# A change to a kernel

A Trainium2 kernel in raw Bass. Each change is traced through the code before it is run; then its result is given, and at the end why.

## The inputs

From the reference program:

~~~python
kernel_name = 'mk_cond_resid_d2_seqx_r8_23d0c1'
~~~

The reference program's inputs, by name, type and shape:

~~~text
x: float32 [2, 512, 128]
cond_256: float32 [2, 32]
L0_cond_rms_w: float32 [128]
L0_cond_wg_W: float32 [128, 8]
L0_cond_wg_b: float32 [8]
L0_cond_gg_W: float32 [32, 8]
L0_cond_gg_b: float32 [8]
L0_cond_W1: float32 [8, 128, 256]
L0_cond_b1: float32 [8, 256]
L0_cond_W2: float32 [8, 256, 256]
L0_cond_b2: float32 [8, 256]
L0_cond_W3: float32 [8, 256, 128]
L0_cond_b3: float32 [8, 128]
L1_cond_q_right: float32 [4, 32]
L1_cond_spectral_gate: float32 [1, 1, 1, 32]
~~~

## The kernel

This version passes the check below.

~~~python
from contextlib import ExitStack
import numpy as np
import concourse.bass as bass
from concourse import mybir
F32 = mybir.dt.float32
F32R = mybir.dt.float32r
ACT = mybir.ActivationFunctionType
ALU = mybir.AluOpType
AX = mybir.AxisListType
P = 128
B, S, H = 2, 512, 128
E, M, G = 8, 256, 32
MC = M // P
TB = S // P
T = B * TB
QC = 4
QD = H // QC
UNITS = E * B
STACK = (0, 32, 64)
RMS_EPS = 1e-6
NORM_EPS = 1e-8
BELOW_ALL = -3.0e38
W1_AT = 0
W2_AT = [M, 2 * M]
W3_AT = [3 * M, 3 * M + H]
W_COLS = 3 * M + MC * H
W_HALF = W_COLS // 2
SMALL = {}
_at = 0
for _name, _width in (("rms_w", 1), ("wg_W", E), ("q_right", QC), ("q_left", 2), ("gate", 1), ("rank", E),
                      ("right_sign", QC), ("left_sign", QC * QC), ("channel", QD), ("ident", P)):
    SMALL[_name] = (_at, _at + _width)
    _at += _width
SMALL_COLS = _at
def moe_rotate(nc, x, x_t, small, gate_rows, weights, biases, b3, out):
    cw_dram = nc.dram_tensor("cw_dram", [E, T * P], F32, kind="Internal").ap()
    ctx = ExitStack()
    with ctx:
        def sb(name, shape, dt=F32):
            return ctx.enter_context(nc.sbuf_tensor(name, shape, dt))
        def pb(name):
            return ctx.enter_context(nc.psum_tensor(name, [P, 512], F32))
        def sem(name):
            return ctx.enter_context(nc.semaphore(name))
        xT = sb("xT", [P, B, S])
        x_hi = sb("x_hi", [P, B, S], F32R)
        x_lo = sb("x_lo", [P, B, S], F32R)
        x_tok = sb("x_tok", [P, T, H])
        x_sq = sb("x_sq", [P, T, H])
        ident_r = sb("ident_r", [P, P], F32R)
        sm = sb("sm", [P, SMALL_COLS])
        gr = sb("gr", [G + 2, B + E])
        b3_raw = sb("b3_raw", [P, H])
        b3_parts = sb("b3_parts", [P, H], F32R)
        cw_raw = sb("cw_raw", [P, T * P])
        cw_parts = sb("cw_parts", [P, T * P], F32R)
        w_raw = [sb(f"w_raw{i}", [P, W_COLS]) for i in range(2)]
        w_hi = [sb(f"w_hi{i}", [P, W_COLS], F32R) for i in range(2)]
        w_lo = [sb(f"w_lo{i}", [P, W_COLS], F32R) for i in range(2)]
        bias = [sb(f"bias{i}", [P, 2 * MC]) for i in range(2)]
        cw_all = [sb(f"cw_all{i}", [P, T * P]) for i in range(2)]
        h1 = sb("h1", [P, MC, S])
        h1_hi = [sb(f"h1_hi{b}", [P, MC, S], F32R) for b in range(B)]
        h1_lo = [sb(f"h1_lo{b}", [P, MC, S], F32R) for b in range(B)]
        z2 = sb("z2", [P, MC, S])
        h2_hi = [sb(f"h2_hi{b}", [P, MC, S], F32R) for b in range(B)]
        h2_lo = [sb(f"h2_lo{b}", [P, MC, S], F32R) for b in range(B)]
        x1T = sb("x1T", [P, B, S])
        out_sb = sb("out_sb", [P, B, S])
        minus_half = sb("minus_half", [P, T])
        wg_s = sb("wg_s", [P, E])
        ssq = sb("ssq", [P, T])
        ms = sb("ms", [P, T])
        rinv = sb("rinv", [P, T])
        logit = sb("logit", [P, T, E])
        top = sb("top", [P, T])
        below = sb("below", [P, T, E])
        prob = sb("prob", [P, T, E])
        key = sb("key", [P, T, E])
        best = sb("best", [P, T])
        first = sb("first", [P, T, E])
        rest = sb("rest", [P, T, E])
        second = sb("second", [P, T, E])
        total = sb("total", [P, T])
        scale = sb("scale", [P, T])
        cw = sb("cw", [P, E, T])
        cw_rows = sb("cw_rows", [E * T, P])
        q_sq = sb("q_sq", [P, QC + 2])
        q_pair = sb("q_pair", [P, 3])
        q_sum = sb("q_sum", [P, 2])
        q_norm = sb("q_norm", [P, 2])
        q_scale = sb("q_scale", [P, 1])
        right = sb("right", [P, QC])
        turned = sb("turned", [P, QC, QC])
        turned2 = sb("turned2", [P, QC, 2])
        turned1 = sb("turned1", [P, QC])
        part_a = sb("part_a", [P, QC])
        part_b = sb("part_b", [P, QC])
        coef = sb("coef", [P, QC])
        rot = sb("rot", [P, QC, QD])
        mix = sb("mix", [P, P])
        ps1 = [pb(f"ps1_{c}") for c in range(MC)]
        ps2 = [[pb(f"ps2_{b}_{m}") for m in range(MC)] for b in range(B)]
        acc = [pb(f"acc{b}") for b in range(B)]
        gate_ps = acc[0][:, 0:T * E].rearrange("p (t e) -> p t e", e=E)
        gbias_ps = acc[0][:, T * E:T * E + B * E]
        cwT_ps = acc[1][0:E * T, 0:P]
        fin = [ps1[0], ps1[1], ps2[0][0], ps2[0][1]]
        def small_at(name):
            a, z = SMALL[name]
            return sm[:, a:z]
        rank_bc = small_at("rank").unsqueeze(1).to_broadcast([P, T, E])
        ident = small_at("ident")
        x_in = [sem(f"x_in{b}") for b in range(B)]
        x_tok_in = sem("x_tok_in")
        raw_half_in = sem("raw_half_in")
        cw_half_in = sem("cw_half_in")
        small_in = sem("small_in")
        gr_in = sem("gr_in")
        b3_in = sem("b3_in")
        raw_in = [sem(f"raw_in{i}") for i in range(2)]
        bias_in = [sem(f"bias_in{i}") for i in range(2)]
        cw_in = [sem(f"cw_in{i}") for i in range(2)]
        cw_out = sem("cw_out")
        cw_raw_in = sem("cw_raw_in")
        bias3_done = sem("bias3_done")
        out_done = sem("out_done")
        x_sq_done = sem("x_sq_done")
        ssq_done = sem("ssq_done")
        ident_done = sem("ident_done")
        zeroed = sem("zeroed")
        x_hi_done = sem("x_hi_done")
        x_lo_done = sem("x_lo_done")
        wg_ready = sem("wg_ready")
        gate_done = sem("gate_done")
        ms_done = sem("ms_done")
        rinv_done = sem("rinv_done")
        below_done = sem("below_done")
        prob_done = sem("prob_done")
        cw_done = sem("cw_done")
        cwT_done = sem("cwT_done")
        cw_rows_done = sem("cw_rows_done")
        w_hi_done = sem("w_hi_done")
        w_lo_done = sem("w_lo_done")
        l1_done = sem("l1_done")
        h1_act = sem("h1_act")
        h1_lo_done = sem("h1_lo_done")
        l2_done = sem("l2_done")
        z2_done = sem("z2_done")
        h2_hi_done = sem("h2_hi_done")
        h2_lo_done = sem("h2_lo_done")
        l3_done = sem("l3_done")
        mix_done = sem("mix_done")
        x1_done = sem("x1_done")
        fin_done = sem("fin_done")
        out_ready = sem("out_ready")
        dve_order = sem("dve_order")
        pool_order = sem("pool_order")
        block = ctx.enter_context(nc.Block())
        LOOPS = 3
        def unit(k, s):
            return 4 * k + s, 2 * k + s // 2, (s // 2) % 2, s % 2
        @block.sync
        def _(sp):
            sp.dma_start(sm[:, :], small).then_inc(small_in, 16)
            sp.dma_start(xT[:, 0, :], x_t[:, 0, :]).then_inc(x_in[0], 16)
            sp.dma_start(xT[:, 1, :], x_t[:, 1, :]).then_inc(x_in[1], 16)
            sp.dma_start(w_raw[0][:, W_HALF:], weights[0, :, W_HALF:]).then_inc(raw_in[0], 16)
            for e in range(2):
                sp.dma_start(bias[e][:, :], biases[e]).then_inc(bias_in[e], 16)
            sp.dma_start(w_raw[1][:, :], weights[1]).then_inc(raw_in[1], 16)
            sp.wait_ge(zeroed, 2)
            for row in STACK:
                sp.dma_start(b3_raw[row:row + E, :], b3).then_inc(b3_in, 16)
            sp.wait_ge(cw_rows_done, 1)
            sp.dma_start(cw_dram.rearrange("e (t p) -> (e t) p", p=P), cw_rows[:, :]).then_inc(cw_out, 16)
            sp.wait_ge(cw_out, 16)
            sp.dma_start(cw_all[0][:, 0:S], cw_dram[0:1, 0:S].to_broadcast([P, S])).then_inc(cw_half_in, 16)
            sp.dma_start(cw_all[0][:, S:], cw_dram[0:1, S:].to_broadcast([P, S])).then_inc(cw_in[0], 16)
            sp.dma_start(cw_all[1][:, :], cw_dram[1:2, :].to_broadcast([P, T * P])).then_inc(cw_in[1], 16)
            for row in STACK:
                sp.dma_start(cw_raw[row:row + E, :], cw_dram).then_inc(cw_raw_in, 16)
            with sp.Fori(0, E // 2 - 1) as k:
                for i in range(2):
                    e = 2 * k + i
                    sp.wait_ge(w_lo_done, 2 * e + 2)
                    sp.dma_start(w_raw[i][:, :], weights[bass.ds(e + 2, 1), :, :].rearrange("a p c -> (a p) c")).then_inc(raw_in[i], 16)
                    sp.wait_ge(z2_done, 2 * MC * (e + 1))
                    sp.dma_start(cw_all[i][:, :], cw_dram[bass.ds(e + 2, 1), :].to_broadcast([P, T * P])).then_inc(cw_in[i], 16)
                    sp.dma_start(bias[i][:, :], biases[bass.ds(e + 2, 1), :, :].rearrange("a p c -> (a p) c")).then_inc(bias_in[i], 16)
            for b in range(B):
                rows = out[b].rearrange("(t p) h -> p t h", p=P)
                for h in range(2):
                    t = slice(h * TB // 2, (h + 1) * TB // 2)
                    sp.wait_ge(out_ready, 2 * b + h + 1)
                    sp.dma_start(rows[:, t, :], out_sb[:, b, :].rearrange("p (t h) -> p t h", h=H)[:, t, :]).then_inc(out_done, 16)
            sp.wait_ge(out_done, 16 * 2 * B)
        @block.gpsimd
        def _(pool):
            count = [0]
            def then(ins):
                ins.then_inc(pool_order, 1)
                count[0] += 1
                pool.wait_ge(pool_order, count[0])
            tt = nc.gpsimd.tensor_tensor
            then(nc.gpsimd.memset(minus_half[:, :], -0.5))
            nc.gpsimd.memset(b3_raw[:, :], 0.0).then_inc(zeroed, 1)
            nc.gpsimd.memset(cw_raw[:, :], 0.0).then_inc(zeroed, 1)
            pool.wait_ge(small_in, 16)
            nc.gpsimd.tensor_scalar(wg_s[:, :], small_at("wg_W"), small_at("rms_w"), 1.0, ALU.mult, ALU.mult).then_inc(wg_ready, 1)
            nc.gpsimd.tensor_copy(ident_r[:, :], ident).then_inc(ident_done, 1)
            pool.wait_ge(ms_done, 1)
            tt(rinv[:, :], ms[:, :], minus_half[:, :], ALU.pow).then_inc(rinv_done, 1)
            qr, ql = small_at("q_right"), small_at("q_left")
            tt(q_sq[:, 0:QC], qr, qr, ALU.mult)
            then(tt(q_sq[:, QC:QC + 2], ql, ql, ALU.mult))
            then(tt(q_pair[:, :], q_sq[:, 0:QC + 2:2], q_sq[:, 1:QC + 2:2], ALU.add))
            tt(q_sum[:, 0:1], q_pair[:, 0:1], q_pair[:, 1:2], ALU.add)
            then(nc.gpsimd.tensor_copy(q_sum[:, 1:2], q_pair[:, 2:3]))
            then(nc.gpsimd.tensor_scalar(q_sum[:, :], q_sum[:, :], NORM_EPS, 1.0, ALU.add, ALU.mult))
            then(tt(q_norm[:, :], q_sum[:, :], minus_half[:, 0:2], ALU.pow))
            then(tt(q_scale[:, :], q_norm[:, 0:1], q_norm[:, 1:2], ALU.mult))
            then(tt(q_scale[:, :], q_scale[:, :], small_at("gate"), ALU.mult))
            then(tt(right[:, :], qr, small_at("right_sign"), ALU.mult))
            then(tt(turned[:, :, :], small_at("left_sign").rearrange("p (i k) -> p i k", k=QC),
                    right[:, :].unsqueeze(1).to_broadcast([P, QC, QC]), ALU.mult))
            then(tt(turned2[:, :, :], turned[:, :, 0:2], turned[:, :, 2:4], ALU.add))
            then(tt(turned1[:, :], turned2[:, :, 0], turned2[:, :, 1], ALU.add))
            nc.gpsimd.tensor_scalar(part_a[:, :], right[:, :], ql[:, 0:1], q_scale[:, 0:1], ALU.mult, ALU.mult)
            then(nc.gpsimd.tensor_scalar(part_b[:, :], turned1[:, :], ql[:, 1:2], q_scale[:, 0:1], ALU.mult, ALU.mult))
            then(tt(coef[:, :], part_a[:, :], part_b[:, :], ALU.add))
            then(tt(rot[:, :, :], small_at("channel").unsqueeze(1).to_broadcast([P, QC, QD]),
                    coef[:, :].unsqueeze(2).to_broadcast([P, QC, QD]), ALU.mult))
            tt(mix[:, :], rot[:, :, :].rearrange("p i d -> p (i d)"), ident, ALU.add).then_inc(mix_done, 1)
            lo_b3, lo_cw = slice(STACK[1], STACK[1] + E), slice(STACK[2], STACK[2] + E)
            pool.wait_ge(b3_in, 16 * len(STACK))
            then(nc.gpsimd.tensor_copy(b3_parts[:, :], b3_raw[:, :]))
            tt(b3_parts[lo_b3, :], b3_raw[lo_b3, :], b3_parts[lo_b3, :].bitcast(F32), ALU.subtract).then_inc(bias3_done, 1)
            pool.wait_ge(cw_raw_in, 16 * len(STACK))
            for b in range(B):
                cols = slice(b * S, (b + 1) * S)
                pool.wait_ge(bias3_done, b + 1)
                then(nc.gpsimd.tensor_copy(cw_parts[:, cols], cw_raw[:, cols]))
                tt(cw_parts[lo_cw, cols], cw_raw[lo_cw, cols], cw_parts[lo_cw, cols].bitcast(F32), ALU.subtract).then_inc(bias3_done, 1)
        @block.scalar
        def _(act):
            fn = nc.scalar.activation
            def split_hi(k, s, half):
                _, e, i, _ = unit(k, s)
                cols = slice(half * W_HALF, (half + 1) * W_HALF)
                if half == 0 and s == 0:
                    act.wait_ge(raw_half_in, 16)
                else:
                    act.wait_ge(raw_in[i], 16 * (k + s // 4 + 1))
                if half == 0 and s >= 4:
                    act.wait_ge(l2_done, MC * B * (e - 1))
                if half == 1 and s >= 2:
                    act.wait_ge(l1_done, MC * B * e + 1)
                fn(w_hi[i][:, cols], w_raw[i][:, cols], ACT.Copy).then_inc(w_hi_done, 1)
            def layer1_out(k, s):
                u, e, i, b = unit(k, s)
                if s % 2 == 0:
                    act.wait_ge(bias_in[i], 16 * (k + s // 4 + 1))
                for c in range(MC):
                    act.wait_ge(l1_done, MC * u + c + 1)
                    if s >= 1:
                        act.wait_ge(h1_lo_done, MC * (u - 1) + c + 1)
                    fn(h1[:, c, :], ps1[c][:, :], ACT.Relu, bias=bias[i][:, c:c + 1]).then_inc(h1_act, 1)
                    if s >= 2:
                        act.wait_ge(l2_done, MC * (u - 1))
                    fn(h1_hi[b][:, c, :], ps1[c][:, :], ACT.Relu, bias=bias[i][:, c:c + 1]).then_inc(h1_act, 1)
            def layer2_out(k, s):
                u, e, i, b = unit(k, s)
                if s >= 2:
                    act.wait_ge(l3_done, u - 1)
                for m in range(MC):
                    act.wait_ge(z2_done, MC * u + m + 1)
                    fn(h2_hi[b][:, m, :], z2[:, m, :], ACT.Relu).then_inc(h2_hi_done, 1)
            def step(k, s):
                split = not (isinstance(k, int) and 4 * k + s + 2 >= UNITS)
                if split and s % 2 == 0:
                    split_hi(k, s + 2, 0)
                if not (isinstance(k, int) and 4 * k + s + 1 >= UNITS):
                    layer1_out(k, s + 1)
                if split and s % 2 == 1:
                    split_hi(k, s + 1, 1)
                layer2_out(k, s)
            act.dma_start(x_tok[:, :, :], x.rearrange("b (t p) h -> p (b t) h", p=P)).then_inc(x_tok_in, 16)
            act.dma_start(gr[:, :], gate_rows).then_inc(gr_in, 16)
            act.dma_start(w_raw[0][:, 0:W_HALF], weights[0, :, 0:W_HALF]).then_inc(raw_half_in, 16)
            act.wait_ge(x_tok_in, 16)
            for b in range(B):
                fn(x_sq[:, b * TB:(b + 1) * TB, :], x_tok[:, b * TB:(b + 1) * TB, :], ACT.Square).then_inc(x_sq_done, 1)
            act.wait_ge(x_in[0], 16)
            fn(x_hi[:, 0, :], xT[:, 0, :], ACT.Copy).then_inc(x_hi_done, 1)
            split_hi(0, 0, 0)
            act.wait_ge(x_in[1], 16)
            fn(x_hi[:, 1, :], xT[:, 1, :], ACT.Copy).then_inc(x_hi_done, 1)
            split_hi(0, 0, 1)
            act.wait_ge(below_done, 1)
            fn(prob[:, :, :], below[:, :, :], ACT.Exp).then_inc(prob_done, 1)
            layer1_out(0, 0)
            act.wait_ge(cwT_done, 1)
            fn(cw_rows[:, :], cwT_ps, ACT.Copy).then_inc(cw_rows_done, 1)
            step(0, 0)
            with act.Fori(0, LOOPS) as k:
                for s in range(1, 5):
                    step(k, s)
            for s in range(1, 4):
                step(LOOPS, s)
            act.wait_ge(l3_done, UNITS - 1)
            fn(x1T[:, 0, :], acc[0][:, :], ACT.Copy).then_inc(x1_done, 2)
            act.wait_ge(l3_done, UNITS)
            for h in range(2):
                cols = slice(h * S // 2, (h + 1) * S // 2)
                fn(x1T[:, 1, cols], acc[1][:, cols], ACT.Copy).then_inc(x1_done, 1)
            for b in range(B):
                for h in range(2):
                    cols = slice(h * S // 2, (h + 1) * S // 2)
                    act.wait_ge(fin_done, 2 * b + h + 1)
                    fn(out_sb[:, b, cols], fin[2 * b + h][:, 0:S // 2], ACT.Copy).then_inc(out_ready, 1)
        @block.vector
        def _(dve):
            count = [0]
            def then(ins):
                ins.then_inc(dve_order, 1)
                count[0] += 1
                dve.wait_ge(dve_order, count[0])
            tt, stt = nc.vector.tensor_tensor, nc.vector.scalar_tensor_tensor
            def bc(row):
                return row[:, :].unsqueeze(2).to_broadcast([P, T, E])
            def x_low(b):
                dve.wait_ge(x_hi_done, b + 1)
                tt(x_lo[:, b, :], xT[:, b, :], x_hi[:, b, :].bitcast(F32), ALU.subtract).then_inc(x_lo_done, 1)
            def split_lo(k, s, half):
                _, e, i, _ = unit(k, s)
                cols = slice(half * W_HALF, (half + 1) * W_HALF)
                dve.wait_ge(w_hi_done, 2 * e + half + 1)
                tt(w_lo[i][:, cols], w_raw[i][:, cols], w_hi[i][:, cols].bitcast(F32), ALU.subtract).then_inc(w_lo_done, 1)
            def layer1_low(k, s, c):
                u, e, i, b = unit(k, s)
                dve.wait_ge(h1_act, 2 * (MC * u + c + 1))
                tt(h1_lo[b][:, c, :], h1[:, c, :], h1_hi[b][:, c, :].bitcast(F32), ALU.subtract).then_inc(h1_lo_done, 1)
            def layer2_scale(k, s, m):
                u, e, i, b = unit(k, s)
                if m == 0:
                    if s % 2 == 0:
                        dve.wait_ge(bias_in[i], 16 * (k + s // 4 + 1))
                    if s == 0:
                        dve.wait_ge(cw_half_in, 16)
                    else:
                        dve.wait_ge(cw_in[i], 16 * (k + s // 4 + 1))
                dve.wait_ge(l2_done, MC * u + m + 1)
                if s >= 1:
                    dve.wait_ge(h2_lo_done, MC * u)
                stt(z2[:, m, :], ps2[b][m][:, :], bias[i][:, MC + m:MC + m + 1], cw_all[i][:, b * S:(b + 1) * S],
                    ALU.add, ALU.mult).then_inc(z2_done, 1)
            def layer2_low(k, s, m, n):
                u, e, i, b = unit(k, s)
                dve.wait_ge(h2_hi_done, MC * u + m + n)
                stt(h2_lo[b][:, m:m + n, :], z2[:, m:m + n, :], 0.0, h2_hi[b][:, m:m + n, :].bitcast(F32),
                    ALU.max, ALU.subtract).then_inc(h2_lo_done, n)
            def step(k, s):
                for c in range(MC):
                    if not (isinstance(k, int) and 4 * k + s + 1 >= UNITS):
                        layer1_low(k, s + 1, c)
                    layer2_scale(k, s, c)
                if not (isinstance(k, int) and 4 * k + s + 2 >= UNITS):
                    split_lo(k, (s // 2 + 1) * 2, s % 2)
                layer2_low(k, s, 0, MC)
            for b in range(B):
                dve.wait_ge(x_sq_done, b + 1)
                nc.vector.tensor_reduce(ssq[:, b * TB:(b + 1) * TB], x_sq[:, b * TB:(b + 1) * TB, :], AX.X, ALU.add).then_inc(ssq_done, 1)
            dve.wait_ge(ssq_done, B)
            nc.vector.tensor_scalar(ms[:, :], ssq[:, :], 1.0 / H, RMS_EPS, ALU.mult, ALU.add).then_inc(ms_done, 1)
            x_low(0)
            split_lo(0, 0, 0)
            x_low(1)
            dve.wait_ge(gate_done, 1)
            dve.wait_ge(rinv_done, 1)
            then(tt(logit[:, :, :], gate_ps, bc(rinv), ALU.mult))
            l4 = logit[:, :, :].rearrange("p (b t) e -> p b t e", b=B)
            then(tt(l4, l4, gbias_ps.rearrange("p (b e) -> p b e", b=B).unsqueeze(2).to_broadcast([P, B, TB, E]), ALU.add))
            then(nc.vector.tensor_reduce(top[:, :], logit[:, :, :], AX.X, ALU.max))
            tt(below[:, :, :], logit[:, :, :], bc(top), ALU.subtract).then_inc(below_done, 1)
            dve.wait_ge(below_done, 1)
            then(stt(key[:, :, :], below[:, :, :], 0.0, rank_bc, ALU.is_ge, ALU.mult))
            then(nc.vector.tensor_reduce(best[:, :], key[:, :, :], AX.X, ALU.max))
            then(tt(first[:, :, :], rank_bc, bc(best), ALU.is_equal))
            then(stt(rest[:, :, :], first[:, :, :], BELOW_ALL, below[:, :, :], ALU.mult, ALU.add))
            then(nc.vector.tensor_reduce(top[:, :], rest[:, :, :], AX.X, ALU.max))
            then(tt(rest[:, :, :], rest[:, :, :], bc(top), ALU.is_equal))
            then(tt(key[:, :, :], rest[:, :, :], rank_bc, ALU.mult))
            then(nc.vector.tensor_reduce(best[:, :], key[:, :, :], AX.X, ALU.max))
            then(tt(second[:, :, :], rank_bc, bc(best), ALU.is_equal))
            then(tt(second[:, :, :], first[:, :, :], second[:, :, :], ALU.add))
            dve.wait_ge(prob_done, 1)
            then(nc.vector.tensor_reduce(total[:, :], prob[:, :, :], AX.X, ALU.add))
            then(nc.vector.reciprocal(scale[:, :], total[:, :]))
            then(tt(prob[:, :, :], prob[:, :, :], bc(scale), ALU.mult))
            tt(cw[:, :, :].rearrange("p e t -> p t e"), prob[:, :, :], second[:, :, :], ALU.mult).then_inc(cw_done, 1)
            layer1_low(0, 0, 0)
            layer1_low(0, 0, 1)
            split_lo(0, 0, 1)
            layer1_low(0, 1, 0)
            layer1_low(0, 1, 1)
            split_lo(0, 2, 0)
            for m in range(MC):
                layer2_scale(0, 0, m)
            for m in range(MC):
                layer2_low(0, 0, m, 1)
            with dve.Fori(0, LOOPS) as k:
                for s in range(1, 5):
                    step(k, s)
            step(LOOPS, 1)
            step(LOOPS, 2)
            for m in range(MC):
                layer2_scale(LOOPS, 3, m)
            for m in range(MC):
                layer2_low(LOOPS, 3, m, 1)
        @block.tensor
        def _(pe):
            mm = nc.tensor.matmul
            def product(out_ps, hi_w, lo_w, hi_x, lo_x, start, stop):
                mm(out_ps, hi_w, hi_x, start=start, stop=False)
                mm(out_ps, hi_w, lo_x, start=False, stop=False)
                return mm(out_ps, lo_w, hi_x, start=False, stop=stop)
            def layer1(k, s):
                u, e, i, b = unit(k, s)
                if s % 2 == 0:
                    pe.wait_ge(w_lo_done, 2 * e + 1)
                for c in range(MC):
                    if s >= 1:
                        pe.wait_ge(h1_act, 2 * (MC * (u - 1) + c + 1))
                    w = slice(W1_AT + c * P, W1_AT + (c + 1) * P)
                    product(ps1[c][:, :], w_hi[i][:, w], w_lo[i][:, w], x_hi[:, b, :], x_lo[:, b, :],
                            True, True).then_inc(l1_done, 1)
            def layer2(k, s):
                u, e, i, b = unit(k, s)
                if s % 2 == 0:
                    pe.wait_ge(w_lo_done, 2 * e + 2)
                pe.wait_ge(h1_lo_done, MC * (u + 1))
                for m in range(MC):
                    if s >= 2:
                        pe.wait_ge(z2_done, MC * (u - 2) + m + 1)
                    for c in range(MC):
                        w = slice(W2_AT[c] + m * P, W2_AT[c] + (m + 1) * P)
                        last = product(ps2[b][m][:, :], w_hi[i][:, w], w_lo[i][:, w], h1_hi[b][:, c, :],
                                       h1_lo[b][:, c, :], c == 0, c == MC - 1)
                    last.then_inc(l2_done, 1)
            def layer3(k, s):
                u, e, i, b = unit(k, s)
                final = isinstance(k, int) and 4 * k + s >= UNITS - B
                for c in range(MC):
                    pe.wait_ge(h2_lo_done, MC * u + c + 1)
                    w = slice(W3_AT[c], W3_AT[c] + H)
                    last = product(acc[b][:, :], w_hi[i][:, w], w_lo[i][:, w], h2_hi[b][:, c, :],
                                   h2_lo[b][:, c, :], False, final and c == MC - 1)
                last.then_inc(l3_done, 1)
            def finish(b):
                for t in range(TB):
                    if t % (TB // 2) == 0:
                        pe.wait_ge(x1_done, 2 * b + t // (TB // 2) + 1)
                    cols = slice(t * P, (t + 1) * P)
                    half = t // (TB // 2)
                    at = t % (TB // 2) * P
                    last = mm(fin[2 * b + half][:, at:at + P], x1T[:, b, cols], mix[:, :], start=True, stop=True)
                    if t % (TB // 2) == TB // 2 - 1:
                        last.then_inc(fin_done, 1)
            pe.wait_ge(wg_ready, 1)
            pe.wait_ge(gr_in, 16)
            for b in range(B):
                mm(gbias_ps[:, b * E:(b + 1) * E], gr[:, b:b + 1].to_broadcast([G + 2, P]), gr[:, B:B + E], start=True, stop=True)
            for b in range(B):
                pe.wait_ge(x_in[b], 16)
                for t in range(TB):
                    cols = slice(t * P, (t + 1) * P)
                    n = b * TB + t
                    last = mm(gate_ps[:, n, :], xT[:, b, cols], wg_s[:, :], start=True, stop=True)
            last.then_inc(gate_done, 1)
            pe.wait_ge(x_lo_done, 1)
            layer1(0, 0)
            pe.wait_ge(x_lo_done, 2)
            layer1(0, 1)
            pe.wait_ge(cw_done, 1)
            nc.tensor.transpose(cwT_ps, cw[:, :, :].rearrange("p e t -> p (e t)"), ident).then_inc(cwT_done, 1)
            layer2(0, 0)
            pe.wait_ge(cw_rows_done, 1)
            pe.wait_ge(ident_done, 1)
            for b in range(B):
                mm(acc[b][:, :], ident_r[:, :], x_hi[:, b, :], start=True, stop=False)
                mm(acc[b][:, :], ident_r[:, :], x_lo[:, b, :], start=False, stop=False)
            with pe.Fori(0, LOOPS) as k:
                for s in range(1, 5):
                    layer1(k, s + 1)
                    layer2(k, s)
                    layer3(k, s - 1)
            layer1(LOOPS, 2)
            layer2(LOOPS, 1)
            layer3(LOOPS, 0)
            layer1(LOOPS, 3)
            layer2(LOOPS, 2)
            layer3(LOOPS, 1)
            layer2(LOOPS, 3)
            pe.wait_ge(bias3_done, 3)
            for b in range(B):
                mm(acc[b][:, :], b3_parts[:, :], cw_parts[:, b * S:(b + 1) * S], start=False, stop=False)
            layer3(LOOPS, 2)
            layer3(LOOPS, 3)
            pe.wait_ge(mix_done, 1)
            pe.wait_ge(h1_act, 2 * MC * UNITS)
            finish(0)
            pe.wait_ge(z2_done, MC * (UNITS - 1))
            finish(1)
def _small_operands(a):
    j = np.arange(P) // QD
    d = np.arange(P) % QD
    k = np.arange(QC)
    right = np.array([[1, 1, 1, 1], [-1, 1, -1, 1], [-1, 1, 1, -1], [-1, -1, 1, 1]])
    left = np.array([[0, -1, -1, -1], [1, 0, -1, 1], [1, 1, 0, -1], [1, -1, 1, 0]])
    parts = {
        "rms_w": a["L0_cond_rms_w"].reshape(P, 1),
        "wg_W": a["L0_cond_wg_W"],
        "q_right": a["L1_cond_q_right"][k[None, :] ^ j[:, None], d[:, None]],
        "q_left": a["cond_256"][:, d].T,
        "gate": a["L1_cond_spectral_gate"].reshape(QD)[d].reshape(P, 1),
        "rank": np.broadcast_to(np.arange(E, 0, -1), (P, E)),
        "right_sign": right[:, j].T,
        "left_sign": np.broadcast_to(left.reshape(1, -1), (P, QC * QC)),
        "channel": d[:, None] == np.arange(QD)[None, :],
        "ident": np.eye(P),
    }
    out = np.empty((P, SMALL_COLS), np.float32)
    for name, (lo, hi) in SMALL.items():
        out[:, lo:hi] = parts[name]
    return out
def kernel(**inputs):
    import concourse.bacc as _bacc
    from concourse.bass_utils import run_bass_kernel_spmd as _run
    a = {name: np.asarray(v) for name, v in inputs.items()}
    weights = np.empty((E, P, W_COLS), np.float32)
    weights[:, :, W1_AT:W1_AT + M] = a["L0_cond_W1"]
    for c in range(MC):
        weights[:, :, W2_AT[c]:W2_AT[c] + M] = a["L0_cond_W2"][:, c * P:(c + 1) * P]
        weights[:, :, W3_AT[c]:W3_AT[c] + H] = a["L0_cond_W3"][:, c * P:(c + 1) * P]
    biases = np.stack([a["L0_cond_b1"].reshape(E, MC, P), a["L0_cond_b2"].reshape(E, MC, P)], axis=1)
    gate_rows = np.ones((G + 2, B + E), np.float32)
    gate_rows[0:G, 0:B] = a["cond_256"].T
    gate_rows[0:G, B:] = a["L0_cond_gg_W"]
    gate_rows[G, B:] = a["L0_cond_wg_b"]
    gate_rows[G + 1, B:] = a["L0_cond_gg_b"]
    arrays = {
        "x": np.ascontiguousarray(a["x"]),
        "x_t": np.ascontiguousarray(a["x"].transpose(2, 0, 1)),
        "small": _small_operands(a),
        "gate_rows": gate_rows,
        "weights": weights,
        "biases": np.ascontiguousarray(biases.reshape(E, 2 * MC, P).transpose(0, 2, 1)),
        "b3": np.ascontiguousarray(a["L0_cond_b3"]),
    }
    nc = _bacc.Bacc("TRN2", target_bir_lowering=False, num_devices=1)
    args = [nc.dram_tensor(name, v.shape, F32, kind="ExternalInput").ap() for name, v in arrays.items()]
    out = nc.dram_tensor("out", (B, S, H), F32, kind="ExternalOutput").ap()
    moe_rotate(nc, *args, out)
    r = _run(nc, [arrays], core_ids=[0])
    return r.results[0]["out"]
~~~

## The check

Each version is built for the chip and then run in the instruction-level simulator with its race detector on. The run must end, and the outputs must be finite and agree with the reference within bounds. A version can fail by a data race, a semaphore race, a deadlock, NaN or inf, wrong values, a read of memory that it has not written, or a refusal by the build. The simulator fills memory that was never written with NaN and refuses most reads of bytes that still belong to an earlier tile. The race detector takes semaphore waits and drains, with what follows from them, as order. Queue order serves between TensorE's matmuls and transposes, except in the row-tile case below; on another engine it does not order a compute instruction's write after an earlier compute instruction's read, whatever the distance. It also counts as data races, when nothing orders them, two engines on one PSUM bank and 32-partition quadrant, reads included; two matmuls from different row tiles of one tiling mode into one bank and quadrant; and two Pool instructions in which different Q7 cores both read or both write the same 16 partitions, the cores being counted from each operand's start partition. A wait on an engine's compute instruction covers its earlier compute instructions. Most reads of SBUF or PSUM bytes last written under another tensor's name are refused, padding included.

## Change 1, to the kernel above

~~~diff
--- before.py
+++ after.py
@@ -112,7 +112,7 @@
         rank_bc = small_at("rank").unsqueeze(1).to_broadcast([P, T, E])
         ident = small_at("ident")
         x_in = [sem(f"x_in{b}") for b in range(B)]
-        x_tok_in = sem("x_tok_in")
+        x_tok_in = [sem(f"x_tok_in{b}") for b in range(B)]
         raw_half_in = sem("raw_half_in")
         cw_half_in = sem("cw_half_in")
         small_in = sem("small_in")
@@ -130,20 +130,24 @@
         ident_done = sem("ident_done")
         zeroed = sem("zeroed")
         x_hi_done = sem("x_hi_done")
-        x_lo_done = sem("x_lo_done")
+        x_lo_done = [sem(f"x_lo_done{b}") for b in range(B)]
         wg_ready = sem("wg_ready")
         gate_done = sem("gate_done")
         ms_done = sem("ms_done")
         rinv_done = sem("rinv_done")
         below_done = sem("below_done")
+        rest_done = sem("rest_done")
+        total_done = sem("total_done")
         prob_done = sem("prob_done")
         cw_done = sem("cw_done")
         cwT_done = sem("cwT_done")
         cw_rows_done = sem("cw_rows_done")
         w_hi_done = sem("w_hi_done")
         w_lo_done = sem("w_lo_done")
+        w_lo_0b_done = sem("w_lo_0b_done")
         l1_done = sem("l1_done")
         h1_act = sem("h1_act")
+        h1_lo_0_done = sem("h1_lo_0_done")
         h1_lo_done = sem("h1_lo_done")
         l2_done = sem("l2_done")
         z2_done = sem("z2_done")
@@ -156,6 +160,7 @@
         out_ready = sem("out_ready")
         dve_order = sem("dve_order")
         pool_order = sem("pool_order")
+        tokens = x.rearrange("b (t p) h -> p (b t) h", p=P)
         block = ctx.enter_context(nc.Block())
         LOOPS = 3
         def unit(k, s):
@@ -163,8 +168,9 @@
         @block.sync
         def _(sp):
             sp.dma_start(sm[:, :], small).then_inc(small_in, 16)
-            sp.dma_start(xT[:, 0, :], x_t[:, 0, :]).then_inc(x_in[0], 16)
+            sp.dma_start(x_tok[:, 0:TB, :], tokens[:, 0:TB, :]).then_inc(x_tok_in[0], 16)
             sp.dma_start(xT[:, 1, :], x_t[:, 1, :]).then_inc(x_in[1], 16)
+            sp.dma_start(w_raw[0][:, 0:W_HALF], weights[0, :, 0:W_HALF]).then_inc(raw_half_in, 16)
             sp.dma_start(w_raw[0][:, W_HALF:], weights[0, :, W_HALF:]).then_inc(raw_in[0], 16)
             for e in range(2):
                 sp.dma_start(bias[e][:, :], biases[e]).then_inc(bias_in[e], 16)
@@ -180,10 +186,11 @@
             sp.dma_start(cw_all[1][:, :], cw_dram[1:2, :].to_broadcast([P, T * P])).then_inc(cw_in[1], 16)
             for row in STACK:
                 sp.dma_start(cw_raw[row:row + E, :], cw_dram).then_inc(cw_raw_in, 16)
+            sp.wait_ge(w_lo_0b_done, 1)
             with sp.Fori(0, E // 2 - 1) as k:
                 for i in range(2):
                     e = 2 * k + i
-                    sp.wait_ge(w_lo_done, 2 * e + 2)
+                    sp.wait_ge(w_lo_done, 2 * e + 1)
                     sp.dma_start(w_raw[i][:, :], weights[bass.ds(e + 2, 1), :, :].rearrange("a p c -> (a p) c")).then_inc(raw_in[i], 16)
                     sp.wait_ge(z2_done, 2 * MC * (e + 1))
                     sp.dma_start(cw_all[i][:, :], cw_dram[bass.ds(e + 2, 1), :].to_broadcast([P, T * P])).then_inc(cw_in[i], 16)
@@ -211,6 +218,13 @@
             nc.gpsimd.tensor_copy(ident_r[:, :], ident).then_inc(ident_done, 1)
             pool.wait_ge(ms_done, 1)
             tt(rinv[:, :], ms[:, :], minus_half[:, :], ALU.pow).then_inc(rinv_done, 1)
+            pool.wait_ge(x_hi_done, 2)
+            tt(x_lo[:, 1, :], xT[:, 1, :], x_hi[:, 1, :].bitcast(F32), ALU.subtract).then_inc(x_lo_done[1], 1)
+            pool.wait_ge(w_hi_done, 2)
+            tt(w_lo[0][:, W_HALF:], w_raw[0][:, W_HALF:], w_hi[0][:, W_HALF:].bitcast(F32), ALU.subtract).then_inc(w_lo_0b_done, 1)
+            for c in range(MC):
+                pool.wait_ge(h1_act, 2 * (c + 1))
+                tt(h1_lo[0][:, c, :], h1[:, c, :], h1_hi[0][:, c, :].bitcast(F32), ALU.subtract).then_inc(h1_lo_0_done, 1)
             qr, ql = small_at("q_right"), small_at("q_left")
             tt(q_sq[:, 0:QC], qr, qr, ALU.mult)
             then(tt(q_sq[:, QC:QC + 2], ql, ql, ALU.mult))
@@ -263,8 +277,10 @@
                     act.wait_ge(bias_in[i], 16 * (k + s // 4 + 1))
                 for c in range(MC):
                     act.wait_ge(l1_done, MC * u + c + 1)
-                    if s >= 1:
-                        act.wait_ge(h1_lo_done, MC * (u - 1) + c + 1)
+                    if s == 1:
+                        act.wait_ge(h1_lo_0_done, c + 1)
+                    elif s >= 2:
+                        act.wait_ge(h1_lo_done, MC * (u - 2) + c + 1)
                     fn(h1[:, c, :], ps1[c][:, :], ACT.Relu, bias=bias[i][:, c:c + 1]).then_inc(h1_act, 1)
                     if s >= 2:
                         act.wait_ge(l2_done, MC * (u - 1))
@@ -278,18 +294,16 @@
                     fn(h2_hi[b][:, m, :], z2[:, m, :], ACT.Relu).then_inc(h2_hi_done, 1)
             def step(k, s):
                 split = not (isinstance(k, int) and 4 * k + s + 2 >= UNITS)
-                if split and s % 2 == 0:
-                    split_hi(k, s + 2, 0)
+                if split:
+                    split_hi(k, (s // 2 + 1) * 2, s % 2)
                 if not (isinstance(k, int) and 4 * k + s + 1 >= UNITS):
                     layer1_out(k, s + 1)
-                if split and s % 2 == 1:
-                    split_hi(k, s + 1, 1)
                 layer2_out(k, s)
-            act.dma_start(x_tok[:, :, :], x.rearrange("b (t p) h -> p (b t) h", p=P)).then_inc(x_tok_in, 16)
+            act.dma_start(xT[:, 0, :], x_t[:, 0, :]).then_inc(x_in[0], 16)
+            act.dma_start(x_tok[:, TB:T, :], tokens[:, TB:T, :]).then_inc(x_tok_in[1], 16)
             act.dma_start(gr[:, :], gate_rows).then_inc(gr_in, 16)
-            act.dma_start(w_raw[0][:, 0:W_HALF], weights[0, :, 0:W_HALF]).then_inc(raw_half_in, 16)
-            act.wait_ge(x_tok_in, 16)
-            for b in range(B):
+            for b in range(B):
+                act.wait_ge(x_tok_in[b], 16)
                 fn(x_sq[:, b * TB:(b + 1) * TB, :], x_tok[:, b * TB:(b + 1) * TB, :], ACT.Square).then_inc(x_sq_done, 1)
             act.wait_ge(x_in[0], 16)
             fn(x_hi[:, 0, :], xT[:, 0, :], ACT.Copy).then_inc(x_hi_done, 1)
@@ -329,9 +343,6 @@
             tt, stt = nc.vector.tensor_tensor, nc.vector.scalar_tensor_tensor
             def bc(row):
                 return row[:, :].unsqueeze(2).to_broadcast([P, T, E])
-            def x_low(b):
-                dve.wait_ge(x_hi_done, b + 1)
-                tt(x_lo[:, b, :], xT[:, b, :], x_hi[:, b, :].bitcast(F32), ALU.subtract).then_inc(x_lo_done, 1)
             def split_lo(k, s, half):
                 _, e, i, _ = unit(k, s)
                 cols = slice(half * W_HALF, (half + 1) * W_HALF)
@@ -361,21 +372,21 @@
                 stt(h2_lo[b][:, m:m + n, :], z2[:, m:m + n, :], 0.0, h2_hi[b][:, m:m + n, :].bitcast(F32),
                     ALU.max, ALU.subtract).then_inc(h2_lo_done, n)
             def step(k, s):
+                if not (isinstance(k, int) and 4 * k + s + 2 >= UNITS):
+                    split_lo(k, (s // 2 + 1) * 2, s % 2)
                 for c in range(MC):
                     if not (isinstance(k, int) and 4 * k + s + 1 >= UNITS):
                         layer1_low(k, s + 1, c)
                     layer2_scale(k, s, c)
-                if not (isinstance(k, int) and 4 * k + s + 2 >= UNITS):
-                    split_lo(k, (s // 2 + 1) * 2, s % 2)
                 layer2_low(k, s, 0, MC)
             for b in range(B):
                 dve.wait_ge(x_sq_done, b + 1)
                 nc.vector.tensor_reduce(ssq[:, b * TB:(b + 1) * TB], x_sq[:, b * TB:(b + 1) * TB, :], AX.X, ALU.add).then_inc(ssq_done, 1)
             dve.wait_ge(ssq_done, B)
             nc.vector.tensor_scalar(ms[:, :], ssq[:, :], 1.0 / H, RMS_EPS, ALU.mult, ALU.add).then_inc(ms_done, 1)
-            x_low(0)
+            dve.wait_ge(x_hi_done, 1)
+            tt(x_lo[:, 0, :], xT[:, 0, :], x_hi[:, 0, :].bitcast(F32), ALU.subtract).then_inc(x_lo_done[0], 1)
             split_lo(0, 0, 0)
-            x_low(1)
             dve.wait_ge(gate_done, 1)
             dve.wait_ge(rinv_done, 1)
             then(tt(logit[:, :, :], gate_ps, bc(rinv), ALU.mult))
@@ -387,24 +398,27 @@
             then(stt(key[:, :, :], below[:, :, :], 0.0, rank_bc, ALU.is_ge, ALU.mult))
             then(nc.vector.tensor_reduce(best[:, :], key[:, :, :], AX.X, ALU.max))
             then(tt(first[:, :, :], rank_bc, bc(best), ALU.is_equal))
-            then(stt(rest[:, :, :], first[:, :, :], BELOW_ALL, below[:, :, :], ALU.mult, ALU.add))
-            then(nc.vector.tensor_reduce(top[:, :], rest[:, :, :], AX.X, ALU.max))
-            then(tt(rest[:, :, :], rest[:, :, :], bc(top), ALU.is_equal))
+            stt(rest[:, :, :], first[:, :, :], BELOW_ALL, below[:, :, :], ALU.mult, ALU.add).then_inc(rest_done, 1)
+            dve.wait_ge(prob_done, 1)
+            nc.vector.tensor_reduce(total[:, :], prob[:, :, :], AX.X, ALU.add).then_inc(total_done, 1)
+            dve.wait_ge(rest_done, 1)
+            nc.vector.tensor_reduce(top[:, :], rest[:, :, :], AX.X, ALU.max).then_inc(rest_done, 1)
+            dve.wait_ge(total_done, 1)
+            nc.vector.reciprocal(scale[:, :], total[:, :]).then_inc(total_done, 1)
+            dve.wait_ge(rest_done, 2)
+            tt(rest[:, :, :], rest[:, :, :], bc(top), ALU.is_equal).then_inc(rest_done, 1)
+            dve.wait_ge(total_done, 2)
+            tt(prob[:, :, :], prob[:, :, :], bc(scale), ALU.mult).then_inc(total_done, 1)
+            dve.wait_ge(rest_done, 3)
             then(tt(key[:, :, :], rest[:, :, :], rank_bc, ALU.mult))
             then(nc.vector.tensor_reduce(best[:, :], key[:, :, :], AX.X, ALU.max))
             then(tt(second[:, :, :], rank_bc, bc(best), ALU.is_equal))
             then(tt(second[:, :, :], first[:, :, :], second[:, :, :], ALU.add))
-            dve.wait_ge(prob_done, 1)
-            then(nc.vector.tensor_reduce(total[:, :], prob[:, :, :], AX.X, ALU.add))
-            then(nc.vector.reciprocal(scale[:, :], total[:, :]))
-            then(tt(prob[:, :, :], prob[:, :, :], bc(scale), ALU.mult))
+            dve.wait_ge(total_done, 3)
             tt(cw[:, :, :].rearrange("p e t -> p t e"), prob[:, :, :], second[:, :, :], ALU.mult).then_inc(cw_done, 1)
-            layer1_low(0, 0, 0)
-            layer1_low(0, 0, 1)
-            split_lo(0, 0, 1)
+            split_lo(0, 2, 0)
             layer1_low(0, 1, 0)
             layer1_low(0, 1, 1)
-            split_lo(0, 2, 0)
             for m in range(MC):
                 layer2_scale(0, 0, m)
             for m in range(MC):
@@ -413,7 +427,11 @@
                 for s in range(1, 5):
                     step(k, s)
             step(LOOPS, 1)
-            step(LOOPS, 2)
+            for c in range(MC):
+                layer1_low(LOOPS, 3, c)
+                layer2_scale(LOOPS, 2, c)
+            for m in range(MC):
+                layer2_low(LOOPS, 2, m, 1)
             for m in range(MC):
                 layer2_scale(LOOPS, 3, m)
             for m in range(MC):
@@ -427,8 +445,10 @@
                 return mm(out_ps, lo_w, hi_x, start=False, stop=stop)
             def layer1(k, s):
                 u, e, i, b = unit(k, s)
-                if s % 2 == 0:
-                    pe.wait_ge(w_lo_done, 2 * e + 1)
+                if s == 0:
+                    pe.wait_ge(w_lo_done, 1)
+                elif s % 2 == 0:
+                    pe.wait_ge(w_lo_done, 2 * e)
                 for c in range(MC):
                     if s >= 1:
                         pe.wait_ge(h1_act, 2 * (MC * (u - 1) + c + 1))
@@ -437,9 +457,13 @@
                             True, True).then_inc(l1_done, 1)
             def layer2(k, s):
                 u, e, i, b = unit(k, s)
-                if s % 2 == 0:
-                    pe.wait_ge(w_lo_done, 2 * e + 2)
-                pe.wait_ge(h1_lo_done, MC * (u + 1))
+                if s == 0:
+                    pe.wait_ge(w_lo_0b_done, 1)
+                    pe.wait_ge(h1_lo_0_done, MC)
+                else:
+                    if s % 2 == 0:
+                        pe.wait_ge(w_lo_done, 2 * e + 1)
+                    pe.wait_ge(h1_lo_done, MC * u)
                 for m in range(MC):
                     if s >= 2:
                         pe.wait_ge(z2_done, MC * (u - 2) + m + 1)
@@ -468,19 +492,20 @@
                     if t % (TB // 2) == TB // 2 - 1:
                         last.then_inc(fin_done, 1)
             pe.wait_ge(wg_ready, 1)
-            pe.wait_ge(gr_in, 16)
-            for b in range(B):
-                mm(gbias_ps[:, b * E:(b + 1) * E], gr[:, b:b + 1].to_broadcast([G + 2, P]), gr[:, B:B + E], start=True, stop=True)
             for b in range(B):
                 pe.wait_ge(x_in[b], 16)
                 for t in range(TB):
                     cols = slice(t * P, (t + 1) * P)
                     n = b * TB + t
                     last = mm(gate_ps[:, n, :], xT[:, b, cols], wg_s[:, :], start=True, stop=True)
+                if b == 0:
+                    pe.wait_ge(gr_in, 16)
+                    for r in range(B):
+                        mm(gbias_ps[:, r * E:(r + 1) * E], gr[:, r:r + 1].to_broadcast([G + 2, P]), gr[:, B:B + E], start=True, stop=True)
             last.then_inc(gate_done, 1)
-            pe.wait_ge(x_lo_done, 1)
+            pe.wait_ge(x_lo_done[0], 1)
             layer1(0, 0)
-            pe.wait_ge(x_lo_done, 2)
+            pe.wait_ge(x_lo_done[1], 1)
             layer1(0, 1)
             pe.wait_ge(cw_done, 1)
             nc.tensor.transpose(cwT_ps, cw[:, :, :].rearrange("p e t -> p (e t)"), ident).then_inc(cwT_done, 1)
~~~

### Trace

1. Hunks in order.
- Semaphores: `x_tok_in` and `x_lo_done` become lists; new are `rest_done`, `total_done`, `w_lo_0b_done`, `h1_lo_0_done`; new DRAM view `tokens`.
- SP: loads `x_tok[:, 0:TB]` and the first half of `w_raw[0]`; the `xT[:, 0]` load leaves; new wait on `w_lo_0b_done`; loop wait becomes `2 * e + 1`.
- Pool: takes `x_lo[:, 1]`, the second half of `w_lo[0]`, and `h1_lo[0]` of unit 0.
- ACT: `layer1_out` waits recounted; `split_hi` half 1 moves ahead of `layer1_out`; loads `xT[:, 0]` and `x_tok[:, TB:T]`.
- DVE: `split_lo` moves to the head of `step`; gating chain interleaved; prologue and `step(LOOPS, 2)` rewritten.
- PE: `layer1`, `layer2` waits recounted; `gbias_ps` matmuls move between the two gate batches in `acc[0]`.

2. Loads. Each of `x_in[0]`, `x_tok_in[0]`, `x_tok_in[1]`, `raw_half_in` has one DMA adding 16. The Square on half b waits `x_tok_in[b] >= 16`. ACT and PE wait `x_in[0]`; DVE reads `xT[:, 0]` behind `x_hi_done >= 1`, which follows ACT's wait. Pool reads `xT[:, 1]` behind `x_hi_done >= 2`, which follows `act.wait_ge(x_in[1], 16)`.

3. New counts. `w_lo_done` now has DVE only: (e0, half 0) gives 1, (e1, h0) 2, (e1, h1) 3; in general half 0 of e gives 2e and half 1 gives 2e+1. PE `layer1` waits 2e, `layer2` waits 2e+1: both match. W1 is columns 0–255, inside half 0 (`W_HALF` = 512). SP at e=0 waits `w_lo_0b_done >= 1` and `w_lo_done >= 1`, covering both readers of `w_raw[0]`, with ACT's copies behind them through `w_hi_done`. At e=1 it waits 3, at e=5 it waits 11, all reached by half 1.
`h1_lo_done` starts at unit 1: unit u, chunk c gives 2(u−1)+c+1. `layer2` waits 2u, the last chunk of u. `layer1_out` waits 2(u−2)+c+1, the reader of `h1[:, c]` in unit u−1. The cases s==0 and s==1 arise only outside the loops: loop calls are `layer1_out(k, 2..5)`, `layer1(k, 2..5)`, `layer2(k, 1..4)`; the epilogue's `layer2(LOOPS, 1)` takes the else branch, u=13, wait 26. `layer1_out(0, 1)` waits Pool's `h1_lo_0_done >= c + 1` before rewriting `h1[:, c]`.

4. Does the moved `split_hi` half 1 overwrite weights still being read? In `step(k, s)` with s odd the call is `split_hi(k, s + 1, 1)`, the same arguments as before, with wait `l1_done >= 4e + 1`. At k=0, s=3: e=2, wait 9, the first `layer1` of unit 4, issued by PE in iteration s=3 after `layer3(0, 1)`, the last reader of e0's W3. A wait on that matmul covers the earlier ones. DVE's write to `w_lo` follows through `w_hi_done`. Half 0 keeps `l2_done >= 4(e − 1)`.

5. Is there a cycle? ACT order: `layer1_out(0)`, `cw_rows` copy, step(0,0): split e1h0, l1out(1), l2out(0); step 1: split e1h1 (`l1_done >= 5`), l1out(2), l2out(1); step 2: split e2h0 (`raw_in[0] >= 32`, `l2_done >= 4`); step 3: split e2h1 (`l1_done >= 9`).
PE `layer1(0, 2)` needs `w_lo_done >= 2`, from DVE's prologue `split_lo(0, 2, 0)` after `cw_done`, needing `w_hi_done >= 3` from step(0,0), after `cwT_done`. PE's transpose needs only `layer1(0,1)` (`h1_act` 2 and 4) and `cw_done`; Exp precedes `layer1_out(0,0)` on ACT. `layer2(0,0)` needs Pool only. `layer1(0,2)` also needs `h1_act` 6, 8 from l1out(1), which precedes split e1h1. So `l1_done` reaches 5.
DVE step 1: `split_lo` e1h1 needs `w_hi_done >= 4`, just met; `layer2(0,1)` needs `h1_lo_done >= 2` from the prologue.
Step 3: `layer1` of unit 4 needs `w_lo_done >= 4` from DVE step 2, `h1_act` from l1out(3) in ACT step 2, and PE's earlier `layer3(0,1)` needs `h2_lo_done >= 4` from DVE step 1, and `layer2(0,2)` needs `h1_lo_done >= 4` (DVE step 1) and `w_lo_done >= 3`. None waits on step 3.
`raw_in[0] >= 32` needs SP past `w_lo_done >= 1` only; `raw_in[1] >= 32` needs `z2_done >= 4` (DVE step 1) and `w_lo_done >= 3`, and is first wanted at step 4. Last trip: step(3,1) splits e7h1, waiting `l1_done >= 29`, unit 14, `layer1(LOOPS, 2)`, which follows `layer3(2,3)` of unit 11. No edge points backward.

6. Semaphores with new waits. `raw_in[0]`: the first increment is the second-half load, the reload is issued after `w_lo_0b_done`, which follows ACT's wait of 16. Pool's two `h1_lo_0_done` increments come from one engine in order. The zero-valued waits do not arise: `layer1_out` at u=2 waits 1, 2.

7. Pool's new instructions. All operands lie in SBUF, span 128 partitions from partition 0, so each Q7 core touches its own 16. Outputs are F32R tensors read back by `.bitcast(F32)`, the form of the `b3_parts` subtract on this engine; the inputs are read as fp32. `w_hi_done >= 2` covers the half-1 copy and its load; `h1_act >= 2(c+1)` covers both Relu writes. Neighbours on Pool touch disjoint tensors: `rinv`, `x_lo`, `w_lo[0]`, `h1_lo[0]`, then `q_sq`. Later overwrites: `w_lo[0]` half 1 by DVE at e2 follows `l1_done >= 9`, after `layer2(0,0)` waited `w_lo_0b_done`. `h1_lo[0]` by DVE at unit 2 follows `h1_act` 10, behind `l2_done >= 2`, behind `h1_lo_0_done >= 2`. `h1_hi[0]` is rewritten under the same `l2_done` wait. `rinv` still precedes these, so gating is not held.

8. Gating chain on DVE. `rest` write (`rest_done` 1) is awaited before the max. Is `top` overwritten while `below` reads it? `dve.wait_ge(below_done, 1)` precedes. In-place `rest` waits 2, covering the reduce that read it. `total` → reciprocal waits `total_done` 1; in-place `prob` waits 2, covering the sum that read `prob`. `key` rewrite follows `rest_done >= 3` and the earlier `then` on the reduce of `key`. `cw` waits `total_done >= 3` and the `then` on `second`. The arithmetic is unaltered.

9. DVE step reorder. `split_lo` now follows `layer2_low` of the previous step: `w_lo` against `h2_lo`, `z2`, disjoint. `layer2_scale` keeps `h2_lo_done >= 2u` before rewriting `z2`. The unrolled step(3,2): `layer2_low(m, 1)` waits `h2_hi_done` 29, 30 and increments `h2_lo_done` to 29, 30; `layer2_scale(LOOPS, 3)` waits 30; `layer3(LOOPS, 2)` waits 29, 30 per chunk. `h2_lo[0]` overwrite follows ACT's `l3_done >= 13`.

10. `acc[0]` bank. Every gate and `gbias_ps` matmul has `start=True, stop=True` on disjoint columns (0–63 and 64–79). The Trainium skill, PSUM — Partial Sum Buffer, states that such a flag clears written-bits and not data, so earlier columns survive. Do K=34 and K=128 matmuls collide as different row tiles? Both operands start at partition 0, the same row position, and MATMULs complete in program order. `last` stays bound to the gate matmul, since the `gbias_ps` calls assign nothing; `gate_done` fires on b=1, t=3 and covers the earlier `gbias_ps` writes that DVE reads. `wg_ready` still covers `wg_s`.

11. Weighing. Counts agree on first, middle and last trips, no cycle appears, and values are unchanged. The riskiest new access is ACT's early rewrite of `w_hi[i]` half 1 over W3 of expert e−2, closed by `act.wait_ge(l1_done, MC * B * e + 1)`; next is SP's reload of `w_raw[0]` over Pool's read, closed by `sp.wait_ge(w_lo_0b_done, 1)`. The version is expected to pass.

Verdict before the run: it passes the check (chance of passing: 85 in 100).

### Result

The version passed the check.

## Why change 1 passed

A near version failed with a semaphore race:

~~~text
SemaphoreRace: DVE (I-499) increments semaphore 141:h1_lo_done from 2 to 3 and is not ordered after PE (I-748)'s wait for it >= 2, which can be met by Pool (I-162) (incremented it to 2) and also by this update: on hardware the wait may pass after either.
~~~

From that version to this one (the hunks that bear on the fault; 3 others are left out):

~~~diff
--- before.py
+++ after.py
@@ -145,6 +145,8 @@
         w_hi_done = sem("w_hi_done")
         w_lo_done = sem("w_lo_done")
+        w_lo_0b_done = sem("w_lo_0b_done")
         l1_done = sem("l1_done")
         h1_act = sem("h1_act")
+        h1_lo_0_done = sem("h1_lo_0_done")
         h1_lo_done = sem("h1_lo_done")
         l2_done = sem("l2_done")
@@ -219,9 +222,8 @@
             tt(x_lo[:, 1, :], xT[:, 1, :], x_hi[:, 1, :].bitcast(F32), ALU.subtract).then_inc(x_lo_done[1], 1)
             pool.wait_ge(w_hi_done, 2)
-            pool.wait_ge(w_lo_done, 1)
-            tt(w_lo[0][:, W_HALF:], w_raw[0][:, W_HALF:], w_hi[0][:, W_HALF:].bitcast(F32), ALU.subtract).then_inc(w_lo_done, 1)
+            tt(w_lo[0][:, W_HALF:], w_raw[0][:, W_HALF:], w_hi[0][:, W_HALF:].bitcast(F32), ALU.subtract).then_inc(w_lo_0b_done, 1)
             for c in range(MC):
                 pool.wait_ge(h1_act, 2 * (c + 1))
-                tt(h1_lo[0][:, c, :], h1[:, c, :], h1_hi[0][:, c, :].bitcast(F32), ALU.subtract).then_inc(h1_lo_done, 1)
+                tt(h1_lo[0][:, c, :], h1[:, c, :], h1_hi[0][:, c, :].bitcast(F32), ALU.subtract).then_inc(h1_lo_0_done, 1)
             qr, ql = small_at("q_right"), small_at("q_left")
             tt(q_sq[:, 0:QC], qr, qr, ALU.mult)
@@ -276,6 +278,8 @@
                 for c in range(MC):
                     act.wait_ge(l1_done, MC * u + c + 1)
-                    if s >= 1:
-                        act.wait_ge(h1_lo_done, MC * (u - 1) + c + 1)
+                    if s == 1:
+                        act.wait_ge(h1_lo_0_done, c + 1)
+                    elif s >= 2:
+                        act.wait_ge(h1_lo_done, MC * (u - 2) + c + 1)
                     fn(h1[:, c, :], ps1[c][:, :], ACT.Relu, bias=bias[i][:, c:c + 1]).then_inc(h1_act, 1)
                     if s >= 2:
@@ -453,7 +458,11 @@
             def layer2(k, s):
                 u, e, i, b = unit(k, s)
-                if s % 2 == 0:
-                    pe.wait_ge(w_lo_done, 2 * e + 2)
-                pe.wait_ge(h1_lo_done, MC * (u + 1))
+                if s == 0:
+                    pe.wait_ge(w_lo_0b_done, 1)
+                    pe.wait_ge(h1_lo_0_done, MC)
+                else:
+                    if s % 2 == 0:
+                        pe.wait_ge(w_lo_done, 2 * e + 1)
+                    pe.wait_ge(h1_lo_done, MC * u)
                 for m in range(MC):
                     if s >= 2:
~~~

The change was most exposed where Pool takes over the unit-0 subtraction into `h1_lo[0]` while DVE keeps the later units. In the near version both engines incremented `h1_lo_done`. PE's `layer2(0, 0)` waited `MC * (u + 1)` = 2, meant for Pool's two increments.

DVE's `layer1_low(0, 1, 0)` waits only `h1_act >= 6`, and nothing orders it after PE's wait or after Pool's second increment. The message names this pair: DVE (I-499) taking the count from 2 to 3, PE (I-748) waiting for 2, Pool (I-162) reaching 2. The deciding rule is this: an increment that a wait did not count but that can also meet it is a semaphore race when it is ordered neither after the wait nor after the increments that the wait counted.

In the original kernel DVE was the only incrementer, which protected the same wait. This version restores one incrementer per counter. Pool signals `h1_lo_0_done`, and PE waits `pe.wait_ge(h1_lo_0_done, MC)`. `h1_lo_done` counts DVE alone from unit 1, so `MC * u` in `layer2` and `MC * (u - 2) + c + 1` in `layer1_out` match.

On a chip the near version's early pass looks remote (not run): ACT's write reaching `h1_act` 5 waited `h1_lo_done >= 1`, and Pool's second subtract waited only `h1_act >= 4`, so Pool's second increment would likely land first. The simulator pass settles nothing about timing on the chip.

The trace in hindsight. Steps 3 and 6 decided it: `h1_lo_done` recounted from unit 1, `layer2` waiting 2u, and Pool's `h1_lo_0_done` increments coming from one engine. Step 5 says `raw_in[0] >= 32` needs SP past `w_lo_done >= 1` only, but SP first waits `zeroed`, `cw_rows_done`, `cw_out` and `w_lo_0b_done`; none of these depends on the reload, so the finding of no cycle stands. Step 7 says Pool's new outputs are read back by `.bitcast(F32)`, but the bitcast is on the inputs `x_hi`, `w_hi` and `h1_hi`, and PE reads `x_lo`, `w_lo` and `h1_lo` as F32R. Step 11 ranked the early `w_hi` rewrite and the `w_raw[0]` reload as riskiest; the near run shows the counter shared by Pool and DVE was the live hazard. Step 7 rested on the `b3_parts` subtract for Pool's F32R outputs; the build accepted them. Step 10 argued the K=34 and K=128 matmuls in `acc[0]` share a row position; the checker raised no conflict there.

To carry over. When one item of a counted series moves to a second engine, list every incrementer of the series' semaphore and check that each increment a wait does not count is ordered after that wait or after the increments it counts; if the item gets its own semaphore, recount every later wait on the old one.
